# A change to a kernel

A Trainium2 kernel in raw Bass. Each change is traced through the code before it is run; then its result is given, and at the end why.

## The inputs

From the reference program:

~~~python
kernel_name = 'mk_adj_resnorm_d1_adj_r2_7becdf'
_drawn_inputs = setup_inputs
def setup_inputs(seed: int=0):
    np.random.seed(seed)
    _w = jnp.asarray
    def _rec_inputs():
        import jax
        import jax.numpy as jnp
        _gk = jax.random.key(seed)
        x = -0.0002928 + 1 * jax.random.normal(jax.random.fold_in(_gk, 1), (64, 128, 256), jnp.float32)
        _a = jax.random.bernoulli(jax.random.fold_in(_gk, 2), 0.125, (64, 128, 128))
        _a = jnp.logical_or(_a, jnp.swapaxes(_a, -1, -2))
        _a = jnp.logical_or(_a, jnp.eye(128, dtype=bool))
        adj = _a.astype(jnp.int32)
        return (x, adj)
    x, adj = _rec_inputs()
    def _L0_gnn_setup():
        import jax, jax.numpy as jnp
        import numpy as np
        L = 3
        D = 256
        B, N = (8, 512)
        EPS = 1e-05
        def layernorm(x, gamma, beta):
            mu = jnp.mean(x, axis=-1, keepdims=True)
            var = jnp.var(x, axis=-1, keepdims=True)
            return (x - mu) * jax.lax.rsqrt(var + EPS) * gamma + beta
        key = jax.random.key(seed)
        ks = jax.random.split(key, 12)
        s = 1.0 / np.sqrt(D)
        node_features = jax.random.normal(ks[0], (B, N, D), dtype=jnp.float32)
        adjacency_matrix = jax.random.randint(ks[1], (B, N, N), 0, 2, dtype=jnp.int32)
        return {'node_features': node_features, 'adjacency_matrix': adjacency_matrix, 'attn_w': jax.random.normal(ks[2], (L, 2 * D), dtype=jnp.float32) * (1.0 / np.sqrt(2 * D)), 'attn_b': jax.random.normal(ks[3], (L,), dtype=jnp.float32) * 0.01, 'W1': jax.random.normal(ks[4], (L, D, 4 * D), dtype=jnp.float32) * s, 'b1': jnp.zeros((L, 4 * D), dtype=jnp.float32), 'W2': jax.random.normal(ks[5], (L, 4 * D, D), dtype=jnp.float32) * (1.0 / np.sqrt(4 * D)), 'b2': jnp.zeros((L, D), dtype=jnp.float32), 'g1': jnp.ones((L, D), dtype=jnp.float32), 'beta1': jnp.zeros((L, D), dtype=jnp.float32), 'g2': jnp.ones((L, D), dtype=jnp.float32), 'beta2': jnp.zeros((L, D), dtype=jnp.float32)}
    _L0_gnn_all = _L0_gnn_setup()
    _L0_gnn_in = {k: v for k, v in _L0_gnn_all.items() if k in ('attn_w', 'attn_b', 'W1', 'b1', 'W2', 'b2', 'g1', 'beta1', 'g2', 'beta2')}
    del _L0_gnn_all
    return {'x': x, 'adj': adj, 'L0_gnn_attn_w': _L0_gnn_in['attn_w'], 'L0_gnn_attn_b': _L0_gnn_in['attn_b'], 'L0_gnn_W1': _L0_gnn_in['W1'], 'L0_gnn_b1': _L0_gnn_in['b1'], 'L0_gnn_W2': _L0_gnn_in['W2'], 'L0_gnn_b2': _L0_gnn_in['b2'], 'L0_gnn_g1': _L0_gnn_in['g1'], 'L0_gnn_beta1': _L0_gnn_in['beta1'], 'L0_gnn_g2': _L0_gnn_in['g2'], 'L0_gnn_beta2': _L0_gnn_in['beta2']}
def setup_inputs(seed=0):
    import zlib
    import numpy as np
    out = dict(_drawn_inputs(seed))
    spreads = {'L0_gnn_b1': (0.0, 0.1),
     'L0_gnn_b2': (0.0, 0.1),
     'L0_gnn_g1': (1.0, 0.2),
     'L0_gnn_beta1': (0.0, 0.1),
     'L0_gnn_g2': (1.0, 0.2),
     'L0_gnn_beta2': (0.0, 0.1)}
    factors = {'L0_gnn_attn_b': 64.0}
    for name, (base, spread) in spreads.items():
        noise = np.random.default_rng([zlib.crc32(name.encode()), seed]).standard_normal(out[name].shape)
        drawn = base * np.exp(spread * noise) if base else spread * noise
        out[name] = jnp.asarray(drawn.astype(out[name].dtype))
    for name, factor in factors.items():
        out[name] = (out[name] * factor).astype(out[name].dtype)
    return out
~~~

## The kernel

This version passes the check below. Parts that the changes do not touch are left out, as marked.

~~~python
from contextlib import ExitStack
import concourse.bass as bass
from concourse import mybir
ALU = mybir.AluOpType
ACT = mybir.ActivationFunctionType
F32 = mybir.dt.float32
F32R = mybir.dt.float32r
I32 = mybir.dt.int32
AX_X = mybir.AxisListType.X
P = 128
EPS = 1e-5
MASKED = 1e30
SLOPE = 0.2
def gnn_layers_resnorm_kernel(nc, x, adj, attn_w, attn_b, W1, b1, W2, b2, g1, beta1, g2, beta2, y_dram):
    B, N, D = x.shape
    L, _, F = W1.shape
    G = 4
    NG = B // G
    U = L * NG
    KD = D // P
    KF = F // P
    T = G * N
    GD = G * D
    assert N == P and T == 512 and NG == 16 and KD == 2 and KF == 8
    with ExitStack() as ctx:
        def sb(name, shape, dt=F32):
            return ctx.enter_context(nc.sbuf_tensor(name, shape, dt))
        def psum(name, shape):
            return ctx.enter_context(nc.psum_tensor(name, shape, F32))
        def sem(name):
            return ctx.enter_context(nc.semaphore(name))
        X = sb("X", [P, B * D])
        w1_raw = sb("w1_raw", [P, KD, F])
        w2_raw = sb("w2_raw", [P, KF, D])
        w1_hi = sb("w1_hi", [P, KD, F], F32R)
        w1_lo = sb("w1_lo", [P, KD, F], F32R)
        w2_hi = sb("w2_hi", [P, KF, D], F32R)
        w2_lo = sb("w2_lo", [P, KF, D], F32R)
        wi_rows = sb("wi_rows", [P, L, D])
        wj_rows = sb("wj_rows", [P, L, D])
        bias_attn = sb("bias_attn", [P, L])
        g1_rows = sb("g1_rows", [P, L, D])
        c1_rows = sb("c1_rows", [P, L, D])
        g2_rows = sb("g2_rows", [P, L, D])
        beta2_rows = sb("beta2_rows", [P, L, D])
        g1_cols = sb("g1_cols", [P, L, KD])
        beta1_cols = sb("beta1_cols", [P, L, KD])
        b1_cols = sb("b1_cols", [P, L, KF])
# ... lines 49 to 71 left out
        res1 = sb("res1", [P, GD])
        stats1 = sb("stats1", [P, G, 6])
        moments1 = sb("moments1", [P, G, 2])
# ... lines 75 to 79 left out
        act_out = sb("act_out", [P, 4, T])
        act_hi = sb("act_hi", [P, KF, T], F32R)
        act_lo = sb("act_lo", [P, KF, T], F32R)
        res2 = sb("res2", [P, GD])
        stats2 = sb("stats2", [P, G, 6])
        moments2 = sb("moments2", [P, G, 2])
        scratch2 = sb("scratch2", [P, 4, G])
        y = sb("y", [P, GD])
        stats3 = sb("stats3", [P, G, 6])
        moments3 = sb("moments3", [P, G, 2])
        scratch3 = sb("scratch3", [P, 4, G])
# ... lines 91 to 93 left out
        ps_scores = psum("ps_scores", [P, T])
        ps_pt = psum("ps_pt", [P, T])
        params_in = sem("params_in")
        x_in = sem("x_in")
        adj_landed = sem("adj_landed")
        w1_in = sem("w1_in")
        w2_in = sem("w2_in")
        x_first_in = sem("x_first_in")
        stored = sem("stored")
        norm_const = sem("norm_const")
        neg_ident_done = sem("neg_ident_done")
        ident_done = sem("ident_done")
        w1_split = sem("w1_split")
        w1_hi_done = sem("w1_hi_done")
        w2_split = sem("w2_split")
        w2_hi_done = sem("w2_hi_done")
        c1_done = sem("c1_done")
        bias_mm = sem("bias_mm")
        b1_done = sem("b1_done")
# ... lines 113 to 130 left out
        res1_done = sem("res1_done")
        stats1_done = sem("stats1_done")
        moments1_done = sem("moments1_done")
        norm1_step = sem("norm1_step")
# ... lines 135 to 140 left out
        gelu_done = sem("gelu_done")
        act_hi_done = sem("act_hi_done")
        act_lo_done = sem("act_lo_done")
        mlp_mm = sem("mlp_mm")
        res2_done = sem("res2_done")
        stats2_done = sem("stats2_done")
        moments2_done = sem("moments2_done")
        norm2_step = sem("norm2_step")
# ... lines 149 to 151 left out
        res3_done = sem("res3_done")
        stats3_done = sem("stats3_done")
        moments3_done = sem("moments3_done")
        norm3_step = sem("norm3_step")
        y_done = sem("y_done")
        held = sem("held")
        LAST = (L - 1) * NG
        N_PARAMS = 8 + 2 * KD + L
        def group(u):
            return u % NG
        def layer(u):
            return u // NG
        def xg(u):
            return X[:, bass.ds(group(u) * GD, GD)]
# ... lines 166 to 170 left out
            return params[:, bass.ds(layer(u), 1), :].broadcast_to([P, G, D])
        def col(params, u, c):
            return params[:, bass.ds(layer(u), 1), c]
        def by_graph(ap):
            return ap.rearrange("p (b d) -> p b d", b=G)
        def need(eng, semaphore, value):
            if not isinstance(value, int) or value > 0:
                eng.wait_ge(semaphore, value)
        def hold(eng, semaphore, value):
            need(eng, semaphore, value)
            if not isinstance(value, int):
                eng.sem_inc(held, 1)
        def run_steps(eng, start, step, swap_weights=None, enter_layer=None):
            start()
            step(0, close=False)
            with eng.Fori(0, L - 1) as l:
                if enter_layer is not None:
                    enter_layer(l + 1)
                with eng.Fori(1, NG) as g:
                    step(l * NG + g)
                if swap_weights is not None:
                    swap_weights(l + 1)
                step(l * NG + NG)
            step(LAST + 1)
            with eng.Fori(LAST + 2, U - 3) as t:
                step(t, out=True)
            step(U - 3, out=True, dots=False)
            step(U - 2, out=True, dots=False, scores=False)
            step(U - 1, out=True, dots=False, scores=False, mix=False)
            step(U, out=True, dots=False, scores=False, mix=False, mlp=False)
            step(U + 1, out=True, dots=False, scores=False, mix=False, mlp=False, close=False)
        ctx.enter_context(nc.allow_non_contiguous_dma(reason="3072 small parameters go down the partitions, once"))
        block = ctx.enter_context(nc.Block())
        @block.sync
        def _(sp):
            def param(dst, src):
                sp.dma_start(dst, src).then_inc(params_in, 16)
            def rows_of(src):
                return src.rearrange("(o l) d -> o l d", o=1).broadcast_to([P, L, src.shape[1]])
            def load_x(g):
                sp.dma_start(by_graph(X[:, bass.ds(g * GD, GD)]),
                             x[bass.ds(g * G, G), :, :].rearrange("b i d -> i b d")).then_inc(x_in, 16)
            def load_adj(u):
                need(sp, blocked_done, u)
                sp.dma_start(by_graph(adj_in[:, :]),
                             adj[bass.ds(group(u) * G, G), :, :].rearrange("b i j -> i b j")
                             ).then_inc(adj_landed, 16)
                hold(sp, adj_landed, 16 * u + 16)
            def load_weights(l):
                need(sp, w1_split, KD * l)
                need(sp, bias_mm, l)
                sp.dma_start(w1_raw[:, :, :], W1[bass.ds(l, 1), :, :].rearrange("o (k p) f -> p (o k) f", p=P)
                             ).then_inc(w1_in, 16)
                need(sp, w2_split, l)
                sp.dma_start(w2_raw[:, :, :], W2[bass.ds(l, 1), :, :].rearrange("o (k p) d -> p (o k) d", p=P)
                             ).then_inc(w2_in, 16)
            def start():
                load_x(0)
                param(wi_rows[:, :, :], rows_of(attn_w[:, 0:D]))
                param(wj_rows[:, :, :], rows_of(attn_w[:, D:2 * D]))
                param(bias_attn[:, :], attn_b.rearrange("(o l) -> o l", o=1).broadcast_to([P, L]))
                load_adj(0)
                for k in range(KD):
                    param(g1_cols[:, :, k], g1[:, k * P:(k + 1) * P].rearrange("l p -> p l"))
                    param(beta1_cols[:, :, k], beta1[:, k * P:(k + 1) * P].rearrange("l p -> p l"))
                param(g1_rows[:, :, :], rows_of(g1))
                param(c1_rows[:, :, :], rows_of(beta1))
                param(y[:, 0:L * D].rearrange("p (l d) -> p l d", l=L), rows_of(b2))
                param(g2_rows[:, :, :], rows_of(g2))
                param(beta2_rows[:, :, :], rows_of(beta2))
                for l in range(L):
                    param(b1_cols[:, l, :], b1[l, :].rearrange("(k p) -> p k", p=P))
                load_weights(0)
                sp.wait_ge(x_in, 16)
                load_x(1)
                load_adj(1)
                sp.wait_ge(x_in, 32)
                with sp.Fori(2, NG) as g:
                    load_x(g)
                    hold(sp, x_in, 16 * g + 16)
            def step(t, dots=True, scores=True, mix=True, mlp=True, close=True, out=False):
                if out:
                    n = t - 2 - LAST
                    need(sp, stored, 16 * n)
                    sp.dma_start(by_graph(y[:, :]),
                                 x[bass.ds(group(t - 2) * G, G), :, :].rearrange("b i d -> i b d")
                                 ).then_inc(x_first_in, 16)
                if scores:
                    load_adj(t + 2)
                if out:
                    sp.wait_ge(y_done, G * n + G)
                    sp.dma_start(y_dram[bass.ds(group(t - 2) * G, G), :, :].rearrange("b i d -> i b d"),
                                 by_graph(y[:, :])).then_inc(stored, 16)
            run_steps(sp, start, step, enter_layer=load_weights)
            sp.wait_ge(stored, 16 * NG)
        @block.gpsimd
        def _(pool):
            def offsets(u):
                pool.wait_ge(blocked_done, u + 1)
                hold(pool, neg_si_done, u + 1)
                for b in range(G):
                    pool.tensor_scalar(offset[:, b * N:(b + 1) * N], offset[:, b * N:(b + 1) * N], MASKED,
                                       neg_si[:, b:b + 1], ALU.mult, ALU.add).then_inc(offset_done, 1)
            def scale_and_shift(n, first, moments_done, moments, scratch, norm_step, dst_done):
                var, rstd, nmean, shift = (scratch[:, i, :] for i in range(4))
                pool.wait_ge(moments_done, G * n + G + first)
                hold(pool, dst_done, G * n + first)
                pool.tensor_scalar(var, moments[:, :, 1], EPS, None, ALU.add).then_inc(norm_step, 1)
                pool.tensor_scalar(nmean, moments[:, :, 0], -1.0, None, ALU.mult).then_inc(norm_step, 1)
                pool.wait_ge(norm_step, 4 * n + 2 + first)
                pool.tensor_tensor(rstd, var, minus_half[:, :], ALU.pow).then_inc(norm_step, 1)
                pool.wait_ge(norm_step, 4 * n + 3 + first)
                pool.tensor_tensor(shift, nmean, rstd, ALU.mult).then_inc(norm_step, 1)
# ... lines 284 to 290 left out
            def normalise1(u):
                need(pool, zt_mm, u)
                need(pool, q_step, 2 * u)
                normalise(u, 0, moments1_done, moments1, scratch1, norm1_step, res1, z1, z1_done)
# ... lines 295 to 313 left out
            def start():
# ... lines 315 to 319 left out
                pool.memset(scratch2[:, 0, 0:1], 0.0).then_inc(norm2_step, 1)
                pool.wait_ge(ident_done, 2)
                for tile, fill in ((ident, 1.0), (neg_ident, -1.0)):
                    pool.affine_select(out=tile[:, :], in_=tile[:, :], compare_op=ALU.not_equal, fill=fill, base=0,
                                       pattern=[[-1, P]], channel_multiplier=1).then_inc(ident_done, 1)
                pool.wait_ge(params_in, 16 * N_PARAMS)
                pool.tensor_tensor(c1_rows[:, :, :], c1_rows[:, :, :], y[:, 0:L * D].rearrange("p (l d) -> p l d", l=L), ALU.add
                                   ).then_inc(c1_done, 1)
                pool.wait_ge(norm_const, 1)
                offsets(0)
                normalise1(0)
                offsets(1)
            def step(t, dots=True, scores=True, mix=True, mlp=True, close=True, out=False):
                if mlp:
                    residual1(t)
                if scores:
                    offsets(t + 2)
                if out:
                    scale_and_shift(t - 2 - LAST, 0, moments3_done, moments3, scratch3, norm3_step, y_done)
                if mix:
                    normalise1(t + 1)
                if close:
                    normalise2(t - 1)
                    update_x(t - 1)
            run_steps(pool, start, step)
        @block.scalar
        def _(act):
            def split_weights(l):
                act.wait_ge(w1_in, 16 * l + 16)
                need(act, hid_mm, l * (NG * KF))
                for k in range(KD):
                    act.activation(w1_hi[:, k, :], w1_raw[:, k, :], ACT.Copy, scale=g1_cols[:, bass.ds(l, 1), k]
                                   ).then_inc(w1_hi_done, 1)
                act.wait_ge(w2_in, 16 * l + 16)
                need(act, mlp_mm, l * (NG * 2))
                act.activation(w2_hi[:, :, :], w2_raw[:, :, :], ACT.Copy).then_inc(w2_hi_done, 1)
            def x_high(u):
                need(act, mix_mm, 2 * u)
                need(act, x_lo_done, u)
                act.activation(x_hi[:, :], xg(u), ACT.Copy).then_inc(x_hi_done, 1)
            def softmax_numerators(u):
                act.wait_ge(neg_max_done, u + 1)
                need(act, pt_mm, u)
                need(act, row_inv_done, u)
                for b in range(G):
                    act.activation(prob[:, b * N:(b + 1) * N], neg_scores[:, b * N:(b + 1) * N], ACT.Exp,
                                   bias=neg_max[:, b:b + 1], scale=-1.0, accum_out=row_sum[:, b:b + 1]
                                   ).then_inc(prob_done, 1)
            def pt_high(u):
                act.wait_ge(pt_mm, u + 1)
                need(act, mix_mm, 2 * u)
                need(act, pt_done, u)
                act.activation(pt_hi[:, :], ps_pt[:, :], ACT.Copy).then_inc(pt_hi_done, 1)
            def z_high(u):
                act.wait_ge(zt_mm, u + 1)
                need(act, hid_mm, KF * u)
                need(act, zt_lo_done, u)
                act.activation(zt_hi[:, :, :], ps_mix[:, :, :], ACT.Copy).then_inc(zt_hi_done, 1)
            def gelu(u, c):
# ... lines 379 to 383 left out
                for dst, done in ((act_out[:, c % 4, :], gelu_done), (act_hi[:, c, :], act_hi_done)):
                    act.activation(dst, ps_hid[c % 2][:, :], ACT.Gelu, bias=b1_now[:, c:c + 1]).then_inc(done, 1)
            def load_table(func):
                act.activation(table_junk[:, 0:1], ident[:, 0:1], func)
            def normalise_out(u):
                n = u - LAST
                act.wait_ge(norm3_step, 4 * n + 4)
                for b in range(G):
                    act.activation(y[:, b * D:(b + 1) * D], y[:, b * D:(b + 1) * D], ACT.Identity,
                                   bias=scratch3[:, 3, b:b + 1], scale=scratch3[:, 1, b:b + 1]).then_inc(y_done, 1)
            def start():
                act.wait_ge(x_in, 16)
                x_high(0)
                act.wait_ge(params_in, 16 * N_PARAMS)
                softmax_numerators(0)
                pt_high(0)
                split_weights(0)
                z_high(0)
                act.wait_ge(x_in, 32)
                x_high(1)
                softmax_numerators(1)
                pt_high(1)
            def step(t, dots=True, scores=True, mix=True, mlp=True, close=True, out=False):
                if mlp:
                    for c in range(KF):
                        gelu(t, c)
                if scores:
                    x_high(t + 2)
                    softmax_numerators(t + 2)
                if mix:
                    z_high(t + 1)
                if scores:
                    pt_high(t + 2)
                if out:
                    normalise_out(t - 2)
                if mix:
                    load_table(ACT.Gelu)
            run_steps(act, start, step, swap_weights=split_weights)
        @block.vector
        def _(dve):
            def split_weights(l):
                dve.wait_ge(w1_hi_done, KD * l + KD)
                need(dve, hid_mm, l * (NG * KF))
                for k in range(KD):
                    dve.scalar_tensor_tensor(w1_lo[:, k, :], w1_raw[:, k, :], g1_cols[:, bass.ds(l, 1), k],
                                             w1_hi[:, k, :].bitcast(F32), ALU.mult, ALU.subtract
                                             ).then_inc(w1_split, 1)
                dve.wait_ge(w2_hi_done, l + 1)
                need(dve, mlp_mm, l * (NG * 2))
                dve.tensor_tensor(w2_lo[:, :, :], w2_raw[:, :, :], w2_hi[:, :, :].bitcast(F32), ALU.subtract
                                  ).then_inc(w2_split, 1)
                dve.wait_ge(bias_mm, l + 1)
                dve.tensor_tensor(b1_now[:, :], ps_hid[0][:, 0:KF], b1_cols[:, bass.ds(l, 1), :].rearrange("p o c -> p (o c)"),
                                  ALU.add).then_inc(b1_done, 1)
            def token_dots(u):
                dve.wait_ge(x_in, 16 * group(u) + 16)
                need(dve, neg_si_done, u)
                need(dve, sj_done, u)
                for n in range(2 * G):
# ... lines 443 to 456 left out
            def compare(u):
                dve.wait_ge(adj_landed, 16 * u + 16)
                need(dve, neg_scores_done, u)
                dve.tensor_tensor(by_graph(offset[:, :]), by_graph(adj_in[:, :]),
                                  neg_ident[:, :].unsqueeze(1).broadcast_to([P, G, N]), ALU.is_le
                                  ).then_inc(blocked_done, 1)
# ... lines 463 to 472 left out
            def invert_sums(u):
                dve.wait_ge(prob_done, G * u + G)
                need(dve, res1_done, G * u)
                dve.reciprocal(row_inv[:, :], row_sum[:, :]).then_inc(row_inv_done, 1)
            def x_low(u):
                dve.wait_ge(x_hi_done, u + 1)
                need(dve, mix_mm, 2 * u)
                dve.tensor_tensor(x_lo[:, :], xg(u), x_hi[:, :].bitcast(F32), ALU.subtract).then_inc(x_lo_done, 1)
            def pt_low(u):
                dve.wait_ge(pt_hi_done, u + 1)
                need(dve, mix_mm, 2 * u)
                dve.tensor_tensor(pt_lo[:, :], ps_pt[:, :], pt_hi[:, :].bitcast(F32), ALU.subtract).then_inc(pt_done, 1)
# ... lines 485 to 492 left out
            def statistics(n, first, src, src_done, per_src, stats, stats_done, moments, moments_done, norm_step):
                need(dve, moments_done, G * n + first)
                for b in range(G):
                    if b % (G // per_src) == 0:
                        dve.wait_ge(src_done, per_src * n + b // (G // per_src) + 1)
                    dve.bn_stats(stats[:, b, :], src[:, b * D:(b + 1) * D]).then_inc(stats_done, 1)
                need(dve, norm_step, 4 * n + first)
                hold(dve, stats_done, G * n + G)
                for b in range(G):
                    dve.bn_aggr(moments[:, b, :], stats[:, b, :]).then_inc(moments_done, 1)
            def statistics1(u):
                statistics(u, 0, res1, res1_done, G, stats1, stats1_done, moments1, moments1_done, norm1_step)
            def z_low(u):
                dve.wait_ge(zt_hi_done, u + 1)
                need(dve, hid_mm, KF * u)
                dve.tensor_tensor(zt_lo[:, :, :], ps_mix[:, :, :], zt_hi[:, :, :].bitcast(F32), ALU.subtract
                                  ).then_inc(zt_lo_done, 1)
# ... lines 510 to 516 left out
            def add_mlp(u):
# ... lines 518 to 520 left out
                for i in range(2):
                    dve.wait_ge(mlp_mm, 2 * u + i + 1)
                    dve.tensor_tensor(res2[:, i * T:(i + 1) * T], ps_mlp[:, i, :], q[:, i * T:(i + 1) * T], ALU.add
                                      ).then_inc(res2_done, 1)
            def add_input(u):
                n = u - LAST
                dve.wait_ge(x_done, u + 2)
                dve.wait_ge(x_first_in, 16 * n + 16)
                dve.tensor_tensor(y[:, :], xg(u), y[:, :], ALU.add).then_inc(res3_done, 1)
                statistics(n, 0, y, res3_done, 1, stats3, stats3_done, moments3, moments3_done, norm3_step)
            def scores_to_mix(u):
                masked_scores(u)
                x_low(u)
                invert_sums(u)
                pt_low(u)
            def start():
                dve.memset(moments2[:, :, :], 0.0).then_inc(moments2_done, 1)
                dve.wait_ge(ident_done, 4)
                dve.tensor_copy(neg_ident_r[:, :], neg_ident[:, :]).then_inc(neg_ident_done, 1)
                dve.wait_ge(params_in, 16 * N_PARAMS)
                token_dots(0)
                compare(0)
                scores_to_mix(0)
                split_weights(0)
                add_mix(0)
                statistics1(0)
                z_low(0)
                token_dots(1)
                compare(1)
                scores_to_mix(1)
                token_dots(2)
            def step(t, dots=True, scores=True, mix=True, mlp=True, close=True, out=False):
                def low(c):
                    if mlp:
                        act_low(t, c)
                if close:
                    add_mlp(t - 1)
                    statistics(t - 1, 1, res2, res2_done, 2, stats2, stats2_done, moments2, moments2_done, norm2_step)
                low(0)
                if scores:
                    compare(t + 2)
                low(1)
                if mix:
                    add_mix(t + 1)
                low(2)
                if out:
                    add_input(t - 2)
                low(3)
                if mix:
                    statistics1(t + 1)
# ... lines 571 to 574 left out
                    x_low(t + 2)
                if mix:
                    z_low(t + 1)
                if scores:
                    invert_sums(t + 2)
                if dots:
                    token_dots(t + 3)
                if scores:
                    pt_low(t + 2)
            run_steps(dve, start, step, swap_weights=split_weights)
        @block.tensor
        def _(pe):
            def split_product(dst, products, done=None):
                last = None
                for n, (stationary, moving) in enumerate(products):
# ... lines 590 to 592 left out
            def spread_scores(u):
                pe.wait_ge(sj_done, u + 1)
                need(pe, neg_scores_done, u)
                for b in range(G):
                    split_product(ps_scores[:, b * N:(b + 1) * N],
                                  [(half[:, b:b + 1].broadcast_to([P, N]), neg_ident_r[:, :]) for half in (sj_hi, sj_lo)],
                                  scores_mm if b == G - 1 else None)
            def transpose_probs(u):
                pe.wait_ge(prob_done, G * u + G)
                need(pe, pt_done, u)
                for b in range(G):
                    last = pe.transpose(ps_pt[:, b * N:(b + 1) * N], prob[:, b * N:(b + 1) * N], ident[:, :])
                last.then_inc(pt_mm, 1)
# ... lines 606 to 664 left out
            def start():
                pe.wait_ge(ident_done, 4)
                pe.wait_ge(neg_ident_done, 1)
                spread_scores(0)
                transpose_probs(0)
                mix_neighbours(0)
                pe.wait_ge(params_in, 16 * N_PARAMS)
                bias_product(0)
                transpose_z(0)
                spread_scores(1)
                transpose_probs(1)
            def step(t, dots=True, scores=True, mix=True, mlp=True, close=True, out=False):
                if mlp:
                    first_product(t, 0)
                    first_product(t, 1)
# ... lines 680 to 687 left out
                    second_product(t, 0)
                if mix:
                    transpose_z(t + 1)
                if mlp:
                    second_product(t, 1)
                    second_product(t, 2)
                if scores:
                    transpose_probs(t + 2)
                if mlp:
                    second_product(t, 3)
            run_steps(pe, start, step, swap_weights=bias_product)
_INS = ['x', 'adj', 'L0_gnn_attn_w', 'L0_gnn_attn_b', 'L0_gnn_W1', 'L0_gnn_b1', 'L0_gnn_W2', 'L0_gnn_b2',
        'L0_gnn_g1', 'L0_gnn_beta1', 'L0_gnn_g2', 'L0_gnn_beta2']
_OUTS = [((64, 128, 256), 'float32')]
def kernel(**inputs):
# ... lines 703 to 708 left out
    for name in _INS:
        a = _np.ascontiguousarray(inputs[name])
        arrays[f"in_{name}_dram"] = a
        args.append(nc.dram_tensor(f"in_{name}_dram", a.shape, _mybir.dt.from_np(a.dtype), kind="ExternalInput").ap())
    for i, (shape, dtype) in enumerate(_OUTS):
        dt = _mybir.dt.from_np(_np.dtype(dtype))
        args.append(nc.dram_tensor(f"out_{i}_dram", shape, dt, kind="ExternalOutput").ap())
# ... lines 716 to 720 left out
~~~

## The check

Each version is built for the chip and then run in the instruction-level simulator with its race detector on. The run must end, and the outputs must be finite and agree with the reference within bounds. A version can fail by a data race, a semaphore race, a deadlock, NaN or inf, wrong values, a read of memory that it has not written, or a refusal by the build. The simulator fills memory that was never written with NaN and refuses most reads of bytes that still belong to an earlier tile.

## Change 1, to the kernel above

~~~diff
--- before.py
+++ after.py
@@ -84,7 +84,8 @@
         stats2 = sb("stats2", [P, G, 6])
         moments2 = sb("moments2", [P, G, 2])
         scratch2 = sb("scratch2", [P, 4, G])
-        y = sb("y", [P, GD])
+        y_slots = w2_raw[:, :, :].rearrange("p k d -> p (k d)")
+        b2_rows = act_out[:, :, :].rearrange("p s t -> p (s t)")[:, 0:L * D].rearrange("p (l d) -> p l d", l=L)
         stats3 = sb("stats3", [P, G, 6])
         moments3 = sb("moments3", [P, G, 2])
         scratch3 = sb("scratch3", [P, 4, G])
@@ -94,11 +95,12 @@
         ps_scores = psum("ps_scores", [P, T])
         ps_pt = psum("ps_pt", [P, T])
         params_in = sem("params_in")
-        x_in = sem("x_in")
+        attn_in = sem("attn_in")
+        x_in = [sem("x_in_0"), sem("x_in_1"), sem("x_in_2_3"), sem("x_in_rest")]
         adj_landed = sem("adj_landed")
         w1_in = sem("w1_in")
         w2_in = sem("w2_in")
-        x_first_in = sem("x_first_in")
+        y_in = sem("y_in")
         stored = sem("stored")
         norm_const = sem("norm_const")
         neg_ident_done = sem("neg_ident_done")
@@ -156,7 +158,7 @@
         y_done = sem("y_done")
         held = sem("held")
         LAST = (L - 1) * NG
-        N_PARAMS = 8 + 2 * KD + L
+        N_PARAMS = 5 + 2 * KD + L
         def group(u):
             return u % NG
         def layer(u):
@@ -171,6 +173,8 @@
             return params[:, bass.ds(layer(u), 1), :].broadcast_to([P, G, D])
         def col(params, u, c):
             return params[:, bass.ds(layer(u), 1), c]
+        def y_at(u, b=0, count=None):
+            return y_slots[:, bass.ds((u % 2) * GD + b * D, count or GD)]
         def by_graph(ap):
             return ap.rearrange("p (b d) -> p b d", b=G)
         def need(eng, semaphore, value):
@@ -180,42 +184,38 @@
             need(eng, semaphore, value)
             if not isinstance(value, int):
                 eng.sem_inc(held, 1)
-        def run_steps(eng, start, step, swap_weights=None, enter_layer=None):
+        def run_steps(eng, start, step):
             start()
             step(0, close=False)
             with eng.Fori(0, L - 1) as l:
-                if enter_layer is not None:
-                    enter_layer(l + 1)
-                with eng.Fori(1, NG) as g:
+                with eng.Fori(1, NG - 1) as g:
                     step(l * NG + g)
-                if swap_weights is not None:
-                    swap_weights(l + 1)
-                step(l * NG + NG)
+                step(l * NG + NG - 1, next_w1=l + 1)
+                step(l * NG + NG, next_w2=l + 1)
             step(LAST + 1)
-            with eng.Fori(LAST + 2, U - 3) as t:
-                step(t, out=True)
-            step(U - 3, out=True, dots=False)
-            step(U - 2, out=True, dots=False, scores=False)
-            step(U - 1, out=True, dots=False, scores=False, mix=False)
-            step(U, out=True, dots=False, scores=False, mix=False, mlp=False)
-            step(U + 1, out=True, dots=False, scores=False, mix=False, mlp=False, close=False)
+            step(LAST + 2, out=True)
+            with eng.Fori(LAST + 3, U - 3) as t:
+                step(t, out=True, write=True)
+            step(U - 3, out=True, write=True, dots=False)
+            step(U - 2, out=True, write=True, dots=False, scores=False)
+            step(U - 1, out=True, write=True, dots=False, scores=False, mix=False)
+            step(U, out=True, write=True, dots=False, scores=False, mix=False, mlp=False)
+            step(U + 1, out=True, write=True, dots=False, scores=False, mix=False, mlp=False, close=False)
+            step(U + 2, write=True, dots=False, scores=False, mix=False, mlp=False, close=False)
         ctx.enter_context(nc.allow_non_contiguous_dma(reason="3072 small parameters go down the partitions, once"))
         block = ctx.enter_context(nc.Block())
+        def rows_of(src):
+            return src.rearrange("(o l) d -> o l d", o=1).broadcast_to([P, L, src.shape[1]])
         @block.sync
         def _(sp):
-            def param(dst, src):
-                sp.dma_start(dst, src).then_inc(params_in, 16)
-            def rows_of(src):
-                return src.rearrange("(o l) d -> o l d", o=1).broadcast_to([P, L, src.shape[1]])
-            def load_x(g):
-                sp.dma_start(by_graph(X[:, bass.ds(g * GD, GD)]),
-                             x[bass.ds(g * G, G), :, :].rearrange("b i d -> i b d")).then_inc(x_in, 16)
+            def load_x(g, count, landed):
+                sp.dma_start(X[:, g * GD:(g + count) * GD].rearrange("p (b d) -> p b d", b=count * G),
+                             x[g * G:(g + count) * G, :, :].rearrange("b i d -> i b d")).then_inc(landed, 16)
             def load_adj(u):
                 need(sp, blocked_done, u)
                 sp.dma_start(by_graph(adj_in[:, :]),
                              adj[bass.ds(group(u) * G, G), :, :].rearrange("b i j -> i b j")
                              ).then_inc(adj_landed, 16)
-                hold(sp, adj_landed, 16 * u + 16)
             def load_weights(l):
                 need(sp, w1_split, KD * l)
                 need(sp, bias_mm, l)
@@ -225,44 +225,39 @@
                 sp.dma_start(w2_raw[:, :, :], W2[bass.ds(l, 1), :, :].rearrange("o (k p) d -> p (o k) d", p=P)
                              ).then_inc(w2_in, 16)
             def start():
-                load_x(0)
-                param(wi_rows[:, :, :], rows_of(attn_w[:, 0:D]))
-                param(wj_rows[:, :, :], rows_of(attn_w[:, D:2 * D]))
-                param(bias_attn[:, :], attn_b.rearrange("(o l) -> o l", o=1).broadcast_to([P, L]))
+                load_x(0, 1, x_in[0])
+                sp.dma_start(wi_rows[:, :, :], rows_of(attn_w[:, 0:D])).then_inc(attn_in, 16)
+                sp.dma_start(wj_rows[:, :, :], rows_of(attn_w[:, D:2 * D])).then_inc(attn_in, 16)
+                sp.dma_start(bias_attn[:, :], attn_b.rearrange("(o l) -> o l", o=1).broadcast_to([P, L])
+                             ).then_inc(attn_in, 16)
                 load_adj(0)
-                for k in range(KD):
-                    param(g1_cols[:, :, k], g1[:, k * P:(k + 1) * P].rearrange("l p -> p l"))
-                    param(beta1_cols[:, :, k], beta1[:, k * P:(k + 1) * P].rearrange("l p -> p l"))
-                param(g1_rows[:, :, :], rows_of(g1))
-                param(c1_rows[:, :, :], rows_of(beta1))
-                param(y[:, 0:L * D].rearrange("p (l d) -> p l d", l=L), rows_of(b2))
-                param(g2_rows[:, :, :], rows_of(g2))
-                param(beta2_rows[:, :, :], rows_of(beta2))
-                for l in range(L):
-                    param(b1_cols[:, l, :], b1[l, :].rearrange("(k p) -> p k", p=P))
-                load_weights(0)
-                sp.wait_ge(x_in, 16)
-                load_x(1)
+                load_x(1, 1, x_in[1])
+                load_x(2, 2, x_in[2])
+                sp.wait_ge(adj_landed, 16)
                 load_adj(1)
-                sp.wait_ge(x_in, 32)
-                with sp.Fori(2, NG) as g:
-                    load_x(g)
-                    hold(sp, x_in, 16 * g + 16)
-            def step(t, dots=True, scores=True, mix=True, mlp=True, close=True, out=False):
+                load_x(4, NG - 4, x_in[3])
+                sp.wait_ge(adj_landed, 32)
+            def step(t, dots=True, scores=True, mix=True, mlp=True, close=True, out=False, write=False,
+                     next_w1=None, next_w2=None):
+                if scores:
+                    load_adj(t + 2)
+                if next_w1 is not None:
+                    load_weights(next_w1)
                 if out:
-                    n = t - 2 - LAST
-                    need(sp, stored, 16 * n)
-                    sp.dma_start(by_graph(y[:, :]),
-                                 x[bass.ds(group(t - 2) * G, G), :, :].rearrange("b i d -> i b d")
-                                 ).then_inc(x_first_in, 16)
-                if scores:
-                    load_adj(t + 2)
+                    u = t - 2
+                    sp.dma_start(by_graph(y_at(u)), x[bass.ds(group(u) * G, G), :, :].rearrange("b i d -> i b d")
+                                 ).then_inc(y_in, 16)
+                if scores:
+                    hold(sp, adj_landed, 16 * t + 48)
                 if out:
-                    sp.wait_ge(y_done, G * n + G)
-                    sp.dma_start(y_dram[bass.ds(group(t - 2) * G, G), :, :].rearrange("b i d -> i b d"),
-                                 by_graph(y[:, :])).then_inc(stored, 16)
-            run_steps(sp, start, step, enter_layer=load_weights)
-            sp.wait_ge(stored, 16 * NG)
+                    hold(sp, y_in, 16 * (u - LAST) + 16)
+                if write:
+                    u = t - 3
+                    sp.wait_ge(y_done, G * (u - LAST) + G)
+                    sp.dma_start(y_dram[bass.ds(group(u) * G, G), :, :].rearrange("b i d -> i b d"), by_graph(y_at(u))
+                                 ).then_inc(stored, 16)
+                    hold(sp, stored, 16 * (u - LAST) + 16)
+            run_steps(sp, start, step)
         @block.gpsimd
         def _(pool):
             def offsets(u):
@@ -271,6 +266,14 @@
                 for b in range(G):
                     pool.tensor_scalar(offset[:, b * N:(b + 1) * N], offset[:, b * N:(b + 1) * N], MASKED,
                                        neg_si[:, b:b + 1], ALU.mult, ALU.add).then_inc(offset_done, 1)
+            def split_w2(l):
+                pool.wait_ge(w2_in, 16 * l + 16)
+                hold(pool, mlp_mm, l * (NG * 2))
+                pool.tensor_scalar(w2_hi[:, :, :], w2_raw[:, :, :], 1.0, 0.0, ALU.mult, ALU.add
+                                   ).then_inc(w2_hi_done, 1)
+                pool.wait_ge(w2_hi_done, l + 1)
+                pool.tensor_tensor(w2_lo[:, :, :], w2_raw[:, :, :], w2_hi[:, :, :].bitcast(F32), ALU.subtract
+                                   ).then_inc(w2_split, 1)
             def scale_and_shift(n, first, moments_done, moments, scratch, norm_step, dst_done):
                 var, rstd, nmean, shift = (scratch[:, i, :] for i in range(4))
                 pool.wait_ge(moments_done, G * n + G + first)
@@ -322,37 +325,37 @@
                 for tile, fill in ((ident, 1.0), (neg_ident, -1.0)):
                     pool.affine_select(out=tile[:, :], in_=tile[:, :], compare_op=ALU.not_equal, fill=fill, base=0,
                                        pattern=[[-1, P]], channel_multiplier=1).then_inc(ident_done, 1)
-                pool.wait_ge(params_in, 16 * N_PARAMS)
-                pool.tensor_tensor(c1_rows[:, :, :], c1_rows[:, :, :], y[:, 0:L * D].rearrange("p (l d) -> p l d", l=L), ALU.add
-                                   ).then_inc(c1_done, 1)
                 pool.wait_ge(norm_const, 1)
                 offsets(0)
+                offsets(1)
                 normalise1(0)
-                offsets(1)
-            def step(t, dots=True, scores=True, mix=True, mlp=True, close=True, out=False):
+                pool.wait_ge(params_in, 16 * N_PARAMS)
+                pool.tensor_tensor(c1_rows[:, :, :], c1_rows[:, :, :], b2_rows, ALU.add).then_inc(c1_done, 1)
+                split_w2(0)
+            def step(t, dots=True, scores=True, mix=True, mlp=True, close=True, out=False, write=False,
+                     next_w1=None, next_w2=None):
+                if next_w2 is not None:
+                    split_w2(next_w2)
                 if mlp:
                     residual1(t)
                 if scores:
                     offsets(t + 2)
-                if out:
-                    scale_and_shift(t - 2 - LAST, 0, moments3_done, moments3, scratch3, norm3_step, y_done)
                 if mix:
                     normalise1(t + 1)
                 if close:
                     normalise2(t - 1)
                     update_x(t - 1)
+                if out:
+                    scale_and_shift(t - 2 - LAST, 0, moments3_done, moments3, scratch3, norm3_step, y_done)
             run_steps(pool, start, step)
         @block.scalar
         def _(act):
-            def split_weights(l):
+            def split_w1(l):
                 act.wait_ge(w1_in, 16 * l + 16)
                 need(act, hid_mm, l * (NG * KF))
                 for k in range(KD):
                     act.activation(w1_hi[:, k, :], w1_raw[:, k, :], ACT.Copy, scale=g1_cols[:, bass.ds(l, 1), k]
                                    ).then_inc(w1_hi_done, 1)
-                act.wait_ge(w2_in, 16 * l + 16)
-                need(act, mlp_mm, l * (NG * 2))
-                act.activation(w2_hi[:, :, :], w2_raw[:, :, :], ACT.Copy).then_inc(w2_hi_done, 1)
             def x_high(u):
                 need(act, mix_mm, 2 * u)
                 need(act, x_lo_done, u)
@@ -385,25 +388,40 @@
                     act.activation(dst, ps_hid[c % 2][:, :], ACT.Gelu, bias=b1_now[:, c:c + 1]).then_inc(done, 1)
             def load_table(func):
                 act.activation(table_junk[:, 0:1], ident[:, 0:1], func)
-            def normalise_out(u):
+            def normalise_y(u):
                 n = u - LAST
                 act.wait_ge(norm3_step, 4 * n + 4)
                 for b in range(G):
-                    act.activation(y[:, b * D:(b + 1) * D], y[:, b * D:(b + 1) * D], ACT.Identity,
+                    act.activation(y_at(u, b, D), y_at(u, b, D), ACT.Identity,
                                    bias=scratch3[:, 3, b:b + 1], scale=scratch3[:, 1, b:b + 1]).then_inc(y_done, 1)
             def start():
-                act.wait_ge(x_in, 16)
+                def param(dst, src):
+                    act.dma_start(dst, src).then_inc(params_in, 16)
+                act.dma_start(w1_raw[:, :, :], W1[0, :, :].rearrange("(k p) f -> p k f", p=P)).then_inc(w1_in, 16)
+                for k in range(KD):
+                    param(g1_cols[:, :, k], g1[:, k * P:(k + 1) * P].rearrange("l p -> p l"))
+                    param(beta1_cols[:, :, k], beta1[:, k * P:(k + 1) * P].rearrange("l p -> p l"))
+                for l in range(L):
+                    param(b1_cols[:, l, :], b1[l, :].rearrange("(k p) -> p k", p=P))
+                act.wait_ge(ident_done, 4)
+                act.wait_ge(x_in[0], 16)
                 x_high(0)
-                act.wait_ge(params_in, 16 * N_PARAMS)
+                for tile, src in ((g1_rows, g1), (c1_rows, beta1), (g2_rows, g2), (beta2_rows, beta2)):
+                    param(tile[:, :, :], rows_of(src))
+                param(b2_rows, rows_of(b2))
+                act.dma_start(w2_raw[:, :, :], W2[0, :, :].rearrange("(k p) d -> p k d", p=P)).then_inc(w2_in, 16)
                 softmax_numerators(0)
                 pt_high(0)
-                split_weights(0)
+                softmax_numerators(1)
+                act.wait_ge(params_in, 16 * N_PARAMS)
+                split_w1(0)
+                act.wait_ge(x_in[1], 16)
+                x_high(1)
+                pt_high(1)
                 z_high(0)
-                act.wait_ge(x_in, 32)
-                x_high(1)
-                softmax_numerators(1)
-                pt_high(1)
-            def step(t, dots=True, scores=True, mix=True, mlp=True, close=True, out=False):
+                load_table(ACT.Gelu)
+            def step(t, dots=True, scores=True, mix=True, mlp=True, close=True, out=False, write=False,
+                     next_w1=None, next_w2=None):
                 if mlp:
                     for c in range(KF):
                         gelu(t, c)
@@ -412,31 +430,31 @@
                     softmax_numerators(t + 2)
                 if mix:
                     z_high(t + 1)
+                if next_w1 is not None:
+                    split_w1(next_w1)
                 if scores:
                     pt_high(t + 2)
-                if out:
-                    normalise_out(t - 2)
+                if write:
+                    normalise_y(t - 3)
                 if mix:
                     load_table(ACT.Gelu)
-            run_steps(act, start, step, swap_weights=split_weights)
+            run_steps(act, start, step)
         @block.vector
         def _(dve):
-            def split_weights(l):
+            def split_w1(l):
                 dve.wait_ge(w1_hi_done, KD * l + KD)
                 need(dve, hid_mm, l * (NG * KF))
                 for k in range(KD):
                     dve.scalar_tensor_tensor(w1_lo[:, k, :], w1_raw[:, k, :], g1_cols[:, bass.ds(l, 1), k],
                                              w1_hi[:, k, :].bitcast(F32), ALU.mult, ALU.subtract
                                              ).then_inc(w1_split, 1)
-                dve.wait_ge(w2_hi_done, l + 1)
-                need(dve, mlp_mm, l * (NG * 2))
-                dve.tensor_tensor(w2_lo[:, :, :], w2_raw[:, :, :], w2_hi[:, :, :].bitcast(F32), ALU.subtract
-                                  ).then_inc(w2_split, 1)
                 dve.wait_ge(bias_mm, l + 1)
+                need(dve, act_hi_done, l * (NG * KF))
                 dve.tensor_tensor(b1_now[:, :], ps_hid[0][:, 0:KF], b1_cols[:, bass.ds(l, 1), :].rearrange("p o c -> p (o c)"),
                                   ALU.add).then_inc(b1_done, 1)
             def token_dots(u):
-                dve.wait_ge(x_in, 16 * group(u) + 16)
+                dve.wait_ge(x_in[0 if isinstance(u, int) and u == 0 else 1 if isinstance(u, int) and u == 1 else
+                                 2 if isinstance(u, int) and u < 4 else 3], 16)
                 need(dve, neg_si_done, u)
                 need(dve, sj_done, u)
                 for n in range(2 * G):
@@ -495,13 +513,13 @@
                 for b in range(G):
                     if b % (G // per_src) == 0:
                         dve.wait_ge(src_done, per_src * n + b // (G // per_src) + 1)
-                    dve.bn_stats(stats[:, b, :], src[:, b * D:(b + 1) * D]).then_inc(stats_done, 1)
+                    dve.bn_stats(stats[:, b, :], src(b)).then_inc(stats_done, 1)
                 need(dve, norm_step, 4 * n + first)
                 hold(dve, stats_done, G * n + G)
                 for b in range(G):
                     dve.bn_aggr(moments[:, b, :], stats[:, b, :]).then_inc(moments_done, 1)
             def statistics1(u):
-                statistics(u, 0, res1, res1_done, G, stats1, stats1_done, moments1, moments1_done, norm1_step)
+                statistics(u, 0, (lambda b: res1[:, b * D:(b + 1) * D]), res1_done, G, stats1, stats1_done, moments1, moments1_done, norm1_step)
             def z_low(u):
                 dve.wait_ge(zt_hi_done, u + 1)
                 need(dve, hid_mm, KF * u)
@@ -525,37 +543,41 @@
             def add_input(u):
                 n = u - LAST
                 dve.wait_ge(x_done, u + 2)
-                dve.wait_ge(x_first_in, 16 * n + 16)
-                dve.tensor_tensor(y[:, :], xg(u), y[:, :], ALU.add).then_inc(res3_done, 1)
-                statistics(n, 0, y, res3_done, 1, stats3, stats3_done, moments3, moments3_done, norm3_step)
-            def scores_to_mix(u):
-                masked_scores(u)
-                x_low(u)
-                invert_sums(u)
-                pt_low(u)
+                dve.wait_ge(y_in, 16 * n + 16)
+                dve.tensor_tensor(y_at(u), xg(u), y_at(u), ALU.add).then_inc(res3_done, 1)
+                statistics(n, 0, (lambda b: y_at(u, b, D)), res3_done, 1, stats3, stats3_done, moments3, moments3_done, norm3_step)
             def start():
                 dve.memset(moments2[:, :, :], 0.0).then_inc(moments2_done, 1)
                 dve.wait_ge(ident_done, 4)
                 dve.tensor_copy(neg_ident_r[:, :], neg_ident[:, :]).then_inc(neg_ident_done, 1)
-                dve.wait_ge(params_in, 16 * N_PARAMS)
+                dve.wait_ge(attn_in, 48)
                 token_dots(0)
                 compare(0)
-                scores_to_mix(0)
-                split_weights(0)
+                masked_scores(0)
+                x_low(0)
+                token_dots(1)
+                compare(1)
+                invert_sums(0)
+                pt_low(0)
+                masked_scores(1)
                 add_mix(0)
                 statistics1(0)
+                invert_sums(1)
+                x_low(1)
+                dve.wait_ge(params_in, 16 * N_PARAMS)
+                split_w1(0)
+                pt_low(1)
                 z_low(0)
-                token_dots(1)
-                compare(1)
-                scores_to_mix(1)
                 token_dots(2)
-            def step(t, dots=True, scores=True, mix=True, mlp=True, close=True, out=False):
+            def step(t, dots=True, scores=True, mix=True, mlp=True, close=True, out=False, write=False,
+                     next_w1=None, next_w2=None):
                 def low(c):
                     if mlp:
                         act_low(t, c)
                 if close:
                     add_mlp(t - 1)
-                    statistics(t - 1, 1, res2, res2_done, 2, stats2, stats2_done, moments2, moments2_done, norm2_step)
+                    statistics(t - 1, 1, (lambda b: res2[:, b * D:(b + 1) * D]), res2_done, 2, stats2, stats2_done,
+                               moments2, moments2_done, norm2_step)
                 low(0)
                 if scores:
                     compare(t + 2)
@@ -563,8 +585,6 @@
                 if mix:
                     add_mix(t + 1)
                 low(2)
-                if out:
-                    add_input(t - 2)
                 low(3)
                 if mix:
                     statistics1(t + 1)
@@ -575,13 +595,17 @@
                     x_low(t + 2)
                 if mix:
                     z_low(t + 1)
+                if next_w1 is not None:
+                    split_w1(next_w1)
                 if scores:
                     invert_sums(t + 2)
                 if dots:
                     token_dots(t + 3)
                 if scores:
                     pt_low(t + 2)
-            run_steps(dve, start, step, swap_weights=split_weights)
+                if out:
+                    add_input(t - 2)
+            run_steps(dve, start, step)
         @block.tensor
         def _(pe):
             def split_product(dst, products, done=None):
@@ -667,13 +691,14 @@
                 pe.wait_ge(neg_ident_done, 1)
                 spread_scores(0)
                 transpose_probs(0)
+                spread_scores(1)
                 mix_neighbours(0)
                 pe.wait_ge(params_in, 16 * N_PARAMS)
                 bias_product(0)
+                transpose_probs(1)
                 transpose_z(0)
-                spread_scores(1)
-                transpose_probs(1)
-            def step(t, dots=True, scores=True, mix=True, mlp=True, close=True, out=False):
+            def step(t, dots=True, scores=True, mix=True, mlp=True, close=True, out=False, write=False,
+                     next_w1=None, next_w2=None):
                 if mlp:
                     first_product(t, 0)
                     first_product(t, 1)
@@ -688,6 +713,8 @@
                     second_product(t, 0)
                 if mix:
                     transpose_z(t + 1)
+                if next_w1 is not None:
+                    bias_product(next_w1)
                 if mlp:
                     second_product(t, 1)
                     second_product(t, 2)
@@ -695,7 +722,7 @@
                     transpose_probs(t + 2)
                 if mlp:
                     second_product(t, 3)
-            run_steps(pe, start, step, swap_weights=bias_product)
+            run_steps(pe, start, step)
 _INS = ['x', 'adj', 'L0_gnn_attn_w', 'L0_gnn_attn_b', 'L0_gnn_W1', 'L0_gnn_b1', 'L0_gnn_W2', 'L0_gnn_b2',
         'L0_gnn_g1', 'L0_gnn_beta1', 'L0_gnn_g2', 'L0_gnn_beta2']
 _OUTS = [((64, 128, 256), 'float32')]
~~~

### Trace

1. The diff in order.
   - `y` is replaced by `y_slots`, a view of `w2_raw` (2048 columns, two slots of 1024). `b2_rows` is a view of `act_out`, columns 0 to 767.
   - Semaphores: `attn_in` is new, `x_in` becomes four semaphores, and `y_in` replaces `x_first_in`. `N_PARAMS` becomes 5+4+3 = 12.
   - `y_at` picks a slot by `u % 2`.
   - `run_steps`: weight swaps move into steps `l*NG+NG-1` and `l*NG+NG`, and a `write` phase runs one step after `out`.
   - SP: x loads are regrouped, and the `params_in` parameters leave this queue. Y loads and stores are redone.
   - Pool: `split_w2` arrives, `c1_rows` is formed after `normalise1(0)`, and `scale_and_shift` for y moves last.
   - ACT: `split_w1` only, parameter DMAs in `start`, `normalise_y(t-3)`.
   - DVE: `split_w1` with a new `act_hi_done` wait, reordered `start`, `src(b)` lambdas, `add_input` last.
   - PE: reordered `start`, `bias_product(next_w1)` inside the step.

2. Do the counts match? `attn_in` has three DMAs, waited as 48. `params_in` has 4 column loads, 3 for `b1_cols`, 4 row tiles and `b2_rows`: 12, waited as 192. Each is waited at its full total. `w1_in` and `w2_in` take one increment from ACT's queue, then later ones from SP. The SP load for layer 1 waits `w1_split >= 2`, `bias_mm >= 1` and `w2_split >= 1`, each behind consumption of the first load, so the streams do not overlap.

3. Is X always landed when read? `token_dots(0)` waits `x_in[0]`, 1 waits `x_in[1]`, and 2 and 3 (both Python ints, from `start` and step 0) wait `x_in[2]`. The loop begins with `token_dots(4)` at t=1 and waits `x_in[3]`, which covers groups 4 to 15. ACT `x_high(2)` in step 0 has no x wait of its own. It follows `gelu(0, 7)`, whose slot of `act_out[:, c % 4]` must have been freed by DVE's step-0 work, which lies after `token_dots(2)`. The freeing wait is in omitted lines of `gelu` and `act_low`, so nothing is found against it.

4. Can the reordered `start` lock up? `masked_scores(1)` needs `spread_scores(1)`, now ahead of `mix_neighbours(0)` on PE, and `offsets(1)`, now ahead of `normalise1(0)` on Pool. `offsets(1)` needs `blocked_done >= 2`; `compare(1)` is before `masked_scores(1)`. `softmax_numerators(1)` needs `pt_mm >= 1` and `row_inv_done >= 1`, both from graph group 0. `x_low(1)` needs `x_high(1)`, behind parameters and `split_w1(0)` on ACT, neither of which needs DVE at that point. `pt_high(1)` needs `transpose_probs(1)`, behind `bias_product(0)`. No cycle appears in the printed waits.

5. Layer change at t=15. ACT's `split_w1(1)` waits `hid_mm >= 128`. PE `bias_product(1)` writes `ps_hid[0]`, evidenced by DVE's read of `ps_hid[0][:, 0:KF]`. Could `gelu(15, 6)` still be reading that bank? PE runs `transpose_z(16)` first, which consumes `z1`. Pool's `normalise1(16)` follows moments from `statistics1(16)`, and DVE issues that after `low(3)`, which consumes the last gelu results. The chain orders the bank. `b1_now` is rewritten only after `act_hi_done >= 128`, the last gelu of layer 0.

6. `split_w2(1)` at Pool step 16 waits `w2_in >= 32` and `mlp_mm >= 32`, two per group over 16 groups. PE's step-15 products need nothing from Pool step 16. Its operands are all in SBUF, and the subtraction waits `w2_hi_done`. This move closes.

7. Y slots. The last split of `w2_raw` is at t=32 and the first y load at t=34. Before it, `load_adj(36)` waits `blocked_done >= 36`, from `compare(35)` in DVE step 33. That comes after `add_mlp(32)`, which waits `mlp_mm >= 66`, products built from layer-2 `w2_lo`. PE's own wait on `w2_split` is omitted. For reuse, u=34 loads slot 0 at t=36, while u=32 was stored at t=35 with `hold(sp, stored, 16)`. The last store is u=47 at step U+2=50. Indices fit.

8. Y pipeline. In step t DVE does `add_input(t-2)`, Pool does `scale_and_shift` for it, and ACT normalises in step t+1. Pool's hold `y_done >= 4n` concerns t-3, whose `norm3_step` values were posted in the preceding step. No cycle.

9. `b2_rows`: who writes those bytes, who reads them, and who overwrites them? The ACT-queue DMA writes, and Pool reads after `pool.wait_ge(params_in, 16 * N_PARAMS)` in `pool.tensor_tensor(c1_rows..., b2_rows, ALU.add).then_inc(c1_done, 1)`. The overwrite is `gelu(0, 0)`, writing `act_out[:, 0, :]`, columns 0 to 511, and `gelu(0, 1)`, writing 512 to 1023. Both intersect 0 to 767. Is Pool's read ordered before them?

10. ACT reaches `gelu(0, 0)` after its own `params_in` wait, so the DMA write is ordered. From Pool it has only `zt_mm >= 1` through `z_high(0)`. `transpose_z(0)` consumes `z1`, made by `normalise1(0)`. In Pool's new `start`, `normalise1(0)` stands before the `params_in` wait and the `c1_rows` add. Completion of `z1` therefore proves nothing about that later read.

11. Other routes from the read to ACT: `w2_hi_done` and `w2_split` follow it on Pool, but they serve the second product, which consumes gelu output and cannot precede `gelu(0, 0)`. `hid_mm` rests on `w1_hi`, `w1_lo` and `zt`, which come from ACT, DVE and `normalise1(0)`. `b1_done` rests on `bias_mm`, `w1_hi_done` and `params_in`. `offsets(0)` and `offsets(1)` are also earlier than the add. `residual1(0)` is later on Pool and not an input of the first gelu.

12. Could an omitted line hold the edge? Parts of `gelu` and `first_product` are left out, and a wait on `c1_done` there would close it. The diff adds none. Before it, b2 sat in `y`, which gelu never touched, and the add preceded `normalise1(0)`, so the old code had no reason for ACT or PE to await `c1_done`. The natural waiter is Pool's own `residual1`, which is also partly omitted. The Trainium skill's overview says engines run in parallel and synchronise only through semaphores, so the different queues supply no order.

13. Weighing: counts, slots, layer swaps and the y pipeline hold. The exposed place is the borrowing of `act_out` for b2: ACT's first gelu writes bytes that Pool may still be reading, with no printed semaphore chain between them. It is met in the first step, before any y slot is used. Stale-value errors would be a consequence, but a race detector should report the unordered pair first. The forecast is a data race, with doubt left only for the omitted gelu and first-product waits.

Verdict before the run: it fails with a data race (chance of passing: 27 in 100).

### Result

The version failed with a data race.

~~~text
RaceCondition: Single-core race (core 0)
WRITE(act_out) without proper synchronization with prior op READ(act_out) which is Pool instruction #31, but this WRITE is only synchronized with Pool instructions through #30.
Prior Instruction I-307 :  PL TensorTensor wait:S[params_in]>=192 out=[dt.float32@c1_rows_set:[[768, 128], [1, 768]]] in=[dt.float32@c1_rows_set:[[768, 128], [1, 768]], dt.float32@act_out_set:[[2048, 128], [1, 768]]] op=AluOpType.add  update:S[c1_done]++1
Current Instruction I-1125 : ACT Activation wait:S[b1_done]>=1 out=[dt.float32@act_out_set:[[2048, 128], [1, 512]]] in=[dt.float32@ps_hid0_set:[[512, 128], [1, 512]], dt.float32@b1_now_set:[[8, 128], [1, 1]], 1, 0] func=ActivationFunctionType.Gelu  update:S[gelu_done]++1
~~~

## Trying a fix

Steps 9 to 12 found this. Pool instruction #31 is I-307, the `c1_rows` add reading 768 columns of `act_out`; I-1125 is `gelu(0, 0)`, overwriting 512 of them. ACT's known progress ends at Pool #30. A wait on `c1_done` in ACT's `start` supplies the missing edge.

~~~diff
--- before.py
+++ after.py
@@ -420,4 +420,5 @@
                 pt_high(1)
                 z_high(0)
+                act.wait_ge(c1_done, 1)
                 load_table(ACT.Gelu)
             def step(t, dots=True, scores=True, mix=True, mlp=True, close=True, out=False, write=False,
~~~

The new wait precedes both `gelu(0, 0)` and `gelu(0, 1)`, so neither can overwrite b2 before the add has read it. `c1_done` rises once. Pool's add needs `normalise1(0)` and the parameter loads, and ACT has already issued or completed everything these need, so no cycle appears. The risk is a second race hidden until now, in the layer swaps or the y slots, where left-out waits matter. Chance of passing: 86 in 100.

The patched version passed the check.

The run confirms that the `c1_done` wait removes the reported race and that no other fault shows in the simulator; the patched version was not run on a chip. The patch cures the fault and keeps every part of the change. It gives up one overlap: ACT's `load_table(ACT.Gelu)` in `start`, which touches no part of `b2_rows`, now waits for Pool's add as well. A wait one line lower would spare that.

## Why change 1 failed

The Trainium skill's overview gives the rule that the message reports broken: engines run in parallel and synchronise only through semaphores, so overwriting bytes that another engine reads first needs a chain from that read's completion. The `params_in` wait orders only the DMA that filled `b2_rows`. In the passing kernel b2 lay in `y`, which gelu does not write, and the add stood before `normalise1(0)`. On a chip nothing stops gelu values from entering `c1_rows`, so harm is possible there too; not run.

The trace in hindsight. The forecast was right. Steps 9 to 11 decided it: the column overlap, then `z1` proving nothing about a later Pool read. Step 5 is unsupported in "`low(3)`, which consumes the last gelu results": `low(3)` is `act_low(t, 3)`, while gelu runs c from 0 to 7, and the body of `act_low` is left out, so its closing of the `ps_hid[0]` bank does not follow from the printed lines. Step 10 is false in "only": ACT's `start` also waits `ident_done >= 4`, which Pool posts; that post is earlier than the add, so the step's conclusion holds. Step 13 is false in "Stale-value errors": the read would get newer gelu outputs. Steps 3, 7 and 12 rest partly on left-out lines of `gelu`, `act_low`, the second product and `first_product`. The message settles step 12's doubt: no omitted wait ordered the add before gelu. The patched version leaves the layer changes and the y pipeline as change 1 wrote them, and its pass reports no fault there, in the simulator only.

To carry over. When a parameter is parked in a working buffer, check that every write from another engine that reuses its bytes is ordered, directly or through other engines, after the parameter's last read completes. A wait on an output that the reader's engine made before that read does not give this order.
